# A change to a kernel

A Trainium2 kernel in raw Bass. Each change is traced through the code before it is run; then its result is given, and at the end why.

## The inputs

From the reference program:

~~~python
kernel_name = 'mk_adaln_ffn_d1_seqx_r4_6b18a5'
_drawn_inputs = setup_inputs
def setup_inputs(seed: int=0):
    np.random.seed(seed)
    _w = jnp.asarray
    def _rec_inputs():
        import jax
        import jax.numpy as jnp
        _rk = jax.random.key(seed)
        x = -0.000125 + 0.9999 * jax.random.normal(jax.random.fold_in(_rk, 1), (8, 256, 1024), jnp.float32)
        _lenS = 256 - jax.random.randint(jax.random.fold_in(_rk, 7), (8,), 0, max(1, 256 // 4) + 1, jnp.int32)
        _lenS2 = 256 - jax.random.randint(jax.random.fold_in(_rk, 8), (8,), 0, max(1, 256 // 4) + 1, jnp.int32)
        itok_B_3_7 = jax.random.randint(jax.random.fold_in(_rk, 11), (8,), 3, 8, jnp.int32)
        return (x, itok_B_3_7)
    x, itok_B_3_7 = _rec_inputs()
    def _L0_cond_setup():
        import jax, jax.numpy as jnp
        import numpy as np
        MAX_LORAS, OUT, IN = (8, 1024, 1024)
        B, S = (4, 512)
        key = jax.random.key(seed)
        k1, k2, k3 = jax.random.split(key, 3)
        x = jax.random.normal(k1, (B, S, IN), dtype=jnp.float32)
        weight = jax.random.normal(k2, (MAX_LORAS, OUT, IN), dtype=jnp.float32) * 0.02
        adapter_ids = jax.random.randint(k3, (B,), 0, MAX_LORAS, dtype=jnp.int32)
        return {'x': x, 'weight': weight, 'adapter_ids': adapter_ids}
    _L0_cond_all = _L0_cond_setup()
    _L0_cond_in = {k: v for k, v in _L0_cond_all.items() if k in ('weight',)}
    del _L0_cond_all
    def _L0_ffn_setup():
        import jax, jax.numpy as jnp
        import numpy as np
        NUM_EXPERTS = 4
        HIDDEN = 1024
        RANK = 8
        ALPHA = 8.0
        SCALE = ALPHA / RANK
        key = jax.random.key(seed)
        ks = jax.random.split(key, 6)
        B, T, H, E, R = (4, 1024, HIDDEN, NUM_EXPERTS, RANK)
        x = jax.random.normal(ks[0], (B, T, H), dtype=jnp.float32)
        W_up = jax.random.normal(ks[1], (H, H), dtype=jnp.float32) / np.sqrt(H)
        gate_w = jax.random.normal(ks[2], (E, H), dtype=jnp.float32) / np.sqrt(H)
        expert_bias = jnp.zeros((E,), dtype=jnp.float32)
        lora_A = jax.random.normal(ks[3], (E, R, H), dtype=jnp.float32) / np.sqrt(H)
        lora_B = jax.random.normal(ks[4], (E, H, R), dtype=jnp.float32) * 0.01
        return {'x': x, 'W_up': W_up, 'gate_w': gate_w, 'expert_bias': expert_bias, 'lora_A': lora_A, 'lora_B': lora_B}
    _L0_ffn_all = _L0_ffn_setup()
    _L0_ffn_in = {k: v for k, v in _L0_ffn_all.items() if k in ('W_up', 'gate_w', 'expert_bias', 'lora_A', 'lora_B')}
    del _L0_ffn_all
    return {'x': x, 'itok_B_3_7': itok_B_3_7, 'L0_cond_weight': _L0_cond_in['weight'], 'L0_ffn_W_up': _L0_ffn_in['W_up'], 'L0_ffn_gate_w': _L0_ffn_in['gate_w'], 'L0_ffn_expert_bias': _L0_ffn_in['expert_bias'], 'L0_ffn_lora_A': _L0_ffn_in['lora_A'], 'L0_ffn_lora_B': _L0_ffn_in['lora_B']}
def setup_inputs(seed=0):
    import zlib
    import numpy as np
    out = dict(_drawn_inputs(seed))
    spreads = {'L0_ffn_expert_bias': (0.0, 0.8)}
    factors = {'L0_ffn_gate_w': 4.311, 'L0_ffn_lora_A': 3.694, 'L0_ffn_lora_B': 3.695}
    for name, (base, spread) in spreads.items():
        noise = np.random.default_rng([zlib.crc32(name.encode()), seed]).standard_normal(out[name].shape)
        drawn = base * np.exp(spread * noise) if base else spread * noise
        out[name] = jnp.asarray(drawn.astype(out[name].dtype))
    for name, factor in factors.items():
        out[name] = (out[name] * factor).astype(out[name].dtype)
    return out
~~~

## The kernel

This version passes the check below. Parts that the changes do not touch are left out, as marked.

~~~python
from contextlib import ExitStack
import concourse.bass as bass
from concourse import mybir
P = 128
F32 = mybir.dt.float32
F32R = mybir.dt.float32r
ALU = mybir.AluOpType
AX_X = mybir.AxisListType.X
A11, S1, A12, A22, S2, S3, S4 = range(7)
A21 = S1
B11, B21, B22, T1, T2, T3, T4 = range(7)
B12 = T4
def build(nc, xT, x, ids, w, w_up, gl, lora_b, bias, out):
    B, S, H = x.shape
    KC = H // P
    OC = H // P
    T = S // P
    A = w.shape[0] // OC
    E = bias.shape[1]
    ER = lora_b.shape[0]
    R = ER // E
    GL = ER + E
    Q = OC // 2
    HALF = H // 2
    RAWS = 7
    RING = 4
    AHEAD = 3
    HALVES = 2
    HK = KC // HALVES
    QUARTERS = 4
    QK = KC // QUARTERS
    XQ = 4
    XK = KC // XQ
    XD = 2
    XS = KC // XD
    UNITS = 8
    PLAIN = 2
    PARTS = 7
    SUMS = 5
    STEPS = 9
    WARM = 18
    BLOCKS = B * OC
# ... lines 43 to 48 left out
    def splits_after(b):
        done = [n for c in range(OC) for n in splits_at(b, c)]
        return range(done[-1] + 1, min((b + 1) * OC + AHEAD, BLOCKS))
    UNIT_AT = {(0, 5): 0, (0, 6): 1, (0, 7): 2}
    UNITS_AFTER = range(3, UNITS)
    parts_before = [4 * min(b, PLAIN) + PARTS * max(b - PLAIN, 0) for b in range(B + 1)]
    rows_before = [4 * min(b, PLAIN) + 8 * max(b - PLAIN, 0) for b in range(B + 1)]
    sums_before = [SUMS * max(b - PLAIN, 0) for b in range(B + 1)]
    products_before = [PARTS * max(b - PLAIN, 0) for b in range(B + 1)]
    with ExitStack() as ctx:
        spot = (nc.sbuf_base + 31) // 32 * 32
        def place(shape):
            nonlocal spot
            at, n = spot, 4
            for d in shape[1:]:
                n *= d
            spot += (n + 31) // 32 * 32
            assert spot <= nc.sbuf_top, (spot, nc.sbuf_top)
            return at
        def sb(name, shape, dt=F32):
            return nc.alloc_sbuf_tensor_at(name, shape, dt, offset=place(shape))
        def sb_over(first, second, shape):
            at = place(shape)
            return (nc.alloc_sbuf_tensor_at(first, shape, F32, offset=at),
                    nc.alloc_sbuf_tensor_at(second, shape, F32R, offset=at))
        w_raw, w_lo = sb_over("w_raw", "w_lo", [P, RAWS, KC * P])
        w_hi = sb("w_hi", [P, RING, KC * P], F32R)
        x_at = place([P, 2, KC, S])
        x_raw = nc.alloc_sbuf_tensor_at("x_raw", [P, 2, KC, S], F32, offset=x_at)
        x_hilo = nc.alloc_sbuf_tensor_at("x_hilo", [P, 2, KC, S], F32R, offset=x_at)
        up_stage, up_hi = sb_over("up_stage", "up_hi", [P, PARTS, Q, HALF])
        up_raw, up_lo = sb_over("up_raw", "up_lo", [P, PARTS, Q, HALF])
        y_at = place([P, PARTS, Q, 2, P])
        y_raw = nc.alloc_sbuf_tensor_at("y_raw", [P, PARTS, Q, 2, P], F32, offset=y_at)
        y_parts = nc.alloc_sbuf_tensor_at("y_parts", [P, PARTS, Q, 2, P], F32R, offset=y_at)
        y_slot = Q * 2 * P * 4
        gl_raw = nc.alloc_sbuf_tensor_at("gl_raw", [P, 3 * Q, GL], F32, offset=y_at + S2 * y_slot)
        lb_raw = nc.alloc_sbuf_tensor_at("lb_raw", [P, H], F32, offset=y_at + S3 * y_slot)
        warm_f = nc.alloc_sbuf_tensor_at("warm_f", [P, 2 * S], F32, offset=y_at + S4 * y_slot)
        warm = nc.alloc_sbuf_tensor_at("warm", [P, 2 * S], F32R, offset=y_at + S4 * y_slot)
        small = sb("small", [P, 2, S])
        rows = sb("rows", [P, T, H])
        gl_parts = sb("gl_parts", [P, 3 * Q, 2 * GL], F32R)
        lb_parts = sb("lb_parts", [P, H], F32R)
        bias_sb = sb("bias_sb", [P, E])
        rank = sb("rank", [P, E])
        eye_f, eye = sb_over("eye_f", "eye", [P, P])
        fold_f, fold = sb_over("fold_f", "fold", [P, GL])
        g_hi = sb("g_hi", [P, T, P], F32R)
        g_lo = sb("g_lo", [P, T, P], F32R)
        lg = sb("lg", [P, T, E])
        lmax = sb("lmax", [P, T])
        top = sb("top", [P, T, E])
        score = sb("score", [P, T, E])
        smax = sb("smax", [P, T])
        pick = sb("pick", [P, T, E])
        zm = sb("zm", [P, T, ER])
        z_parts = sb("z_parts", [P, T, P], F32R)
        zT = sb("zT", [P, T, P], F32R)
        def bank(name):
            return ctx.enter_context(nc.psum_tensor(name, [P, 512], F32))
        ps_y = [bank(f"ps_y{i}") for i in range(2)]
        ps_u, ps_v, ps_p, ps_l = (bank(f"ps_{n}") for n in ("u", "v", "p", "l"))
        ps_g, ps_z = bank("ps_g"), bank("ps_z")
        ps_plain = {(0, 0): ps_u, (0, 1): ps_v, (1, 0): ps_p, (1, 1): ps_l}
        def sem(name):
            return ctx.enter_context(nc.semaphore(name))
        x_raw_in = [sem(f"x_raw_in{d}") for d in range(XD)]
# ... lines 117 to 120 left out
        gl_in = sem("gl_in")
# ... lines 122 to 130 left out
        up_hi_ready = sem("up_hi_ready")
        up_ready = sem("up_ready")
        t_sum = sem("t_sum")
        t_hi_ready = sem("t_hi_ready")
        t_ready = sem("t_ready")
        gl_sum = sem("gl_sum")
        gl_hi_ready = sem("gl_hi_ready")
        gl_ready = sem("gl_ready")
# ... lines 139 to 144 left out
        y_full_ready = sem("y_full_ready")
        y_sum = sem("y_sum")
        y_hi_ready = sem("y_hi_ready")
        y_ready = sem("y_ready")
        product_done = sem("product_done")
        g_done = sem("g_done")
        g_small_ready = sem("g_small_ready")
        g_full_ready = sem("g_full_ready")
        g_hi_ready = sem("g_hi_ready")
        g_ready = sem("g_ready")
        z_done = sem("z_done")
        z_step = sem("z_step")
        z_parts_ready = sem("z_parts_ready")
        zt_done = sem("zt_done")
        zt_ready = sem("zt_ready")
        out_done = sem("out_done")
        row_step = sem("row_step")
        stored = [sem(f"stored{t}") for t in range(T)]
        block = ctx.enter_context(nc.Block())
        def quarter_of(u):
            r, j, h = u // 4, u // 2 % 2, u % 2
            return ((B11, B12), (B21, B22))[r][h], slice(2 * j, 2 * j + 2), (r, h, j)
        def pair(j):
            return slice(2 * j, 2 * j + 2)
        T_ORDER = (T3, T1, T2, T4)
        def t_count(q, j):
            return 2 * T_ORDER.index(q) + j + 1
        SUM_ORDER = (T3, T2, T1, T4)
        def t_sum_count(q, j):
            return 2 * SUM_ORDER.index(q) + j + 1
        @block.sync
        def _(sp):
# ... lines 177 to 195 left out
                             ).then_inc(up_raw_in[u], 16)
            def load_stage(q, r, h):
                for j in range(2):
                    sp.dma_start(up_stage[:, q, pair(j), :], w_up[r, h, j, :, :].rearrange("p (i n) -> p i n", i=2)
                                 ).then_inc(stage_in[q], 16)
            def load_rows(b):
                for t in range(T):
                    if b > 0:
                        sp.wait_ge(stored[t], b * 16)
                    sp.dma_start(rows[:, t, :], x[b, t * P:(t + 1) * P, :]).then_inc(rows_in[t], 16)
# ... lines 206 to 261 left out
        def _(pool):
# ... lines 263 to 273 left out
            for e in range(E):
                pool.memset(rank[:, e:e + 1], float(E - e)).then_inc(rank_ready, 1)
            pool.wait_ge(gl_in, 16)
            pool.tensor_tensor(gl_raw[:, 2 * Q:3 * Q, :], gl_raw[:, Q:2 * Q, :], gl_raw[:, 0:Q, :], ALU.subtract
                               ).then_inc(gl_sum, 1)
            pool.wait_ge(gl_hi_ready, 1)
            pool.tensor_tensor(gl_parts[:, :, GL:2 * GL], gl_raw[:, :, :], gl_parts[:, :, 0:GL].bitcast(F32),
                               ALU.subtract).then_inc(gl_ready, 1)
        @block.scalar
        def _(act):
            def x_hi(b, q):
                act.wait_ge(x_raw_in[q * XD // XQ], (b + 1) * 16)
                ks = slice(q * XK, (q + 1) * XK)
                act.copy(x_hilo[:, 0, ks, :], x_raw[:, 1, ks, :]).then_inc(x_hi_ready, 1)
# ... lines 288 to 299 left out
            def unit_hi(u):
                q, ks, _ = quarter_of(u)
                act.wait_ge(up_raw_in[u], 16)
                act.copy(up_hi[:, q, ks, :], up_raw[:, q, ks, :]).then_inc(up_hi_ready, 1)
            def t_hi(q):
                for j in range(2):
                    act.wait_ge(t_sum, t_sum_count(q, j))
                    act.copy(up_hi[:, q, pair(j), :], up_raw[:, q, pair(j), :]).then_inc(t_hi_ready, 1)
            def y_small(b, c):
                act.wait_ge(block_done, b * OC + c + 1)
                act.copy(small[:, c % 2, :], ps_y[c % 2][:, S:2 * S]).then_inc(y_small_ready, 1)
            def y_hi_part(p):
                act.copy(y_parts[:, p, :, 0, :], y_raw[:, p, :, 1, :]).then_inc(y_hi_ready, 1)
# ... lines 313 to 320 left out
            def z_back(b):
                for t in range(T):
                    act.wait_ge(zt_done, b * T + t + 1)
                    act.copy(zT[:, t, :], ps_y[t][:, 0:P]).then_inc(zt_ready, 1)
            def constants():
                act.wait_ge(gl_sum, 1)
                act.copy(gl_parts[:, :, 0:GL], gl_raw[:, :, :]).then_inc(gl_hi_ready, 1)
                act.wait_ge(lb_in, 4 * 16)
                act.copy(lb_parts[:, :], lb_raw[:, :]).then_inc(lb_hi_ready, 1)
                act.wait_ge(eye_step, 5)
                act.copy(eye[:, :], eye_f[:, :]).then_inc(eye_ready, 1)
                act.copy(fold[:, :], fold_f[:, :]).then_inc(eye_ready, 1)
            def first_product(b):
# ... lines 334 to 372 left out
            def strassen(b):
# ... lines 374 to 379 left out
                y_hi_part(A22)
                y_hi_part(S4)
                if b + 1 < B:
                    x_hi(b + 1, 0)
                    x_hi(b + 1, 1)
                g_parts(b)
                if b + 1 < B:
                    x_hi(b + 1, 2)
                    x_hi(b + 1, 3)
                z_back(b)
                for n in splits_after(b):
                    w_hi_part(n)
# ... lines 392 to 410 left out
        def _(dve):
            def x_lo(b, q):
                dve.wait_ge(x_hi_ready, b * XQ + q + 1)
                ks = slice(q * XK, (q + 1) * XK)
                dve.tensor_tensor(x_hilo[:, 1, ks, :], x_raw[:, 1, ks, :], x_hilo[:, 0, ks, :].bitcast(F32),
                                  ALU.subtract).then_inc(x_ready, 1)
# ... lines 417 to 421 left out
            def w_lo_part(n):
                for h in range(HALVES):
                    dve.wait_ge(w_hi_ready, n * QUARTERS + (h + 1) * (QUARTERS // HALVES))
                    part = slice(h * HK * P, (h + 1) * HK * P)
                    dve.tensor_tensor(w_lo[:, n % RAWS, part], w_raw[:, n % RAWS, part],
                                      w_hi[:, n % RING, part].bitcast(F32), ALU.subtract
                                      ).then_inc(w_ready, QUARTERS // HALVES)
            def unit_lo(u):
                q, ks, _ = quarter_of(u)
                dve.wait_ge(up_hi_ready, u + 1)
                dve.tensor_tensor(up_lo[:, q, ks, :], up_raw[:, q, ks, :], up_hi[:, q, ks, :].bitcast(F32),
                                  ALU.subtract).then_inc(up_ready, 1)
            def t_raw(q, j):
                ks = pair(j)
                if q == T3:
                    dve.wait_ge(stage_in[T1], 32)
                    dve.wait_ge(stage_in[T3], 32)
                    ins = dve.tensor_tensor(up_raw[:, T3, ks, :], up_stage[:, T1, ks, :], up_stage[:, T3, ks, :],
                                            ALU.subtract)
                elif q == T2:
                    dve.wait_ge(stage_in[T2], 32)
                    dve.wait_ge(t_sum, t_sum_count(T3, j))
                    ins = dve.tensor_tensor(up_raw[:, T2, ks, :], up_raw[:, T3, ks, :], up_stage[:, T2, ks, :],
                                            ALU.add)
                elif q == T1:
                    dve.wait_ge(t_sum, t_sum_count(T2, j))
                    ins = dve.tensor_tensor(up_raw[:, T1, ks, :], up_stage[:, T1, ks, :], up_raw[:, T2, ks, :],
                                            ALU.subtract)
                else:
                    dve.wait_ge(stage_in[T4], 32)
                    ins = dve.tensor_tensor(up_raw[:, T4, ks, :], up_stage[:, T4, ks, :], up_raw[:, T2, ks, :],
                                            ALU.subtract)
                ins.then_inc(t_sum, 1)
            def t_lo(q, j):
                dve.wait_ge(t_hi_ready, t_count(q, j))
                dve.tensor_tensor(up_lo[:, q, pair(j), :], up_raw[:, q, pair(j), :],
                                  up_hi[:, q, pair(j), :].bitcast(F32), ALU.subtract).then_inc(t_ready, 1)
            def lora_b_lo():
                dve.wait_ge(lb_hi_ready, 1)
                dve.tensor_tensor(lb_parts[2 * ER:P, :], lb_raw[2 * ER:P, :], lb_parts[2 * ER:P, :].bitcast(F32),
                                  ALU.subtract).then_inc(lb_ready, 1)
            def y_full(b, c):
                p = A11 if c < Q else A12
# ... lines 465 to 469 left out
            def y_add(to, a, c, op, ks=slice(0, Q)):
                dve.tensor_tensor(y_raw[:, to, ks, 1, :], y_raw[:, a, ks, 1, :], y_raw[:, c, ks, 1, :], op
                                  ).then_inc(y_sum, 1)
            def y_lo_part(b, n, p):
                dve.wait_ge(y_hi_ready, parts_before[b] + n)
                dve.tensor_tensor(y_parts[:, p, :, 1, :], y_raw[:, p, :, 1, :], y_parts[:, p, :, 0, :].bitcast(F32),
                                  ALU.subtract).then_inc(y_ready, 1)
            def add_row(b, t, j, ps, after=0):
                part = slice(j * HALF, (j + 1) * HALF)
                if after:
                    dve.wait_ge(row_step, rows_before[b] + after)
                dve.tensor_tensor(rows[:, t, part], ps[:, :], rows[:, t, part], ALU.add).then_inc(row_step, 1)
            def g_full(b):
                dve.wait_ge(g_small_ready, b + 1)
                dve.tensor_tensor(small[0:2 * GL, 1, :].rearrange("p (t n) -> p t n", t=T),
                                  ps_g[0:2 * GL, :].rearrange("p (t j n) -> p t j n", t=T, j=2)[:, :, 0, :],
                                  small[0:2 * GL, 0, :].rearrange("p (t n) -> p t n", t=T), ALU.add
                                  ).then_inc(g_full_ready, 1)
            def g_lo_part(b):
                dve.wait_ge(g_hi_ready, b + 1)
                dve.tensor_tensor(g_lo[0:2 * GL, :, :], small[0:2 * GL, 1, :].rearrange("p (t n) -> p t n", t=T),
                                  g_hi[0:2 * GL, :, :].bitcast(F32), ALU.subtract).then_inc(g_ready, 1)
            def choose(b):
                def link(i, ins):
                    ins.then_inc(z_step, 1)
                    dve.wait_ge(z_step, b * (STEPS - 1) + i)
                if b == 0:
                    dve.wait_ge(bias_in, 16)
                    dve.wait_ge(rank_ready, E)
                z = ps_z[:, 0:T * GL].rearrange("p (t n) -> p t n", t=T)
                wide = [P, T, E]
                dve.wait_ge(z_done, b + 1)
                link(1, dve.tensor_tensor(lg[:, :, :], z[:, :, ER:GL], bias_sb[:, :].unsqueeze(1).to_broadcast(wide),
                                          ALU.add))
                link(2, dve.reduce_max(lmax[:, :], lg[:, :, :], AX_X))
                link(3, dve.tensor_tensor(top[:, :, :], lg[:, :, :], lmax[:, :].unsqueeze(2).to_broadcast(wide),
                                          ALU.is_ge))
                link(4, dve.tensor_tensor(score[:, :, :], top[:, :, :], rank[:, :].unsqueeze(1).to_broadcast(wide),
                                          ALU.mult))
                link(5, dve.reduce_max(smax[:, :], score[:, :, :], AX_X))
                link(6, dve.tensor_tensor(pick[:, :, :], score[:, :, :], smax[:, :].unsqueeze(2).to_broadcast(wide),
                                          ALU.is_equal))
                for t in range(T):
                    ins = dve.tensor_tensor(zm[:, t, :].rearrange("p (e r) -> p e r", r=R),
                                            z[:, t, 0:ER].rearrange("p (e r) -> p e r", r=R),
                                            pick[:, t, :].unsqueeze(2).to_broadcast([P, E, R]), ALU.mult)
                link(7, ins)
                quads = z_parts[:, :, :].rearrange("p t (k j n) -> p t k j n", k=2, j=2)
                for t in range(T):
                    twice = zm[:, t, :].unsqueeze(1).to_broadcast([P, 2, ER])
                    ins = dve.tensor_copy(quads[:, t, :, 0, :], twice)
                link(8, ins)
                for t in range(T):
                    twice = zm[:, t, :].unsqueeze(1).to_broadcast([P, 2, ER])
                    dve.tensor_tensor(quads[:, t, :, 1, :], twice, quads[:, t, :, 0, :].bitcast(F32), ALU.subtract
                                      ).then_inc(z_parts_ready, 1)
            def first_product(b):
                for c in range(OC):
                    if c == OC - 1 and b >= PLAIN:
                        dve.wait_ge(y_full_ready, b * OC + c)
                        y_add(S2, A22, S3, ALU.subtract, slice(0, Q - 1))
                    y_full(b, c)
                    if c == 3 and b >= PLAIN:
# ... lines 533 to 553 left out
            def plain(b):
# ... lines 555 to 570 left out
                g_lo_part(b)
                for q in range(XQ):
                    x_lo(b + 1, q)
                choose(b)
                for n in splits_after(b):
                    w_lo_part(n)
                for i, (t, j) in enumerate(((0, 0), (0, 1), (1, 0), (1, 1))):
                    dve.wait_ge(rows_in[t], (b + 1) * 16)
                    dve.wait_ge(out_done, b * 4 + i + 1)
                    add_row(b, t, j, ps_plain[t, j])
            def strassen(b):
                dve.wait_ge(y_full_ready, (b + 1) * OC)
                y_add(S2, A22, S3, ALU.subtract, slice(Q - 1, Q))
# ... lines 584 to 588 left out
                y_lo_part(b, 3, S2)
                dve.wait_ge(rows_in[0], (b + 1) * 16)
                dve.wait_ge(product_done, products_before[b] + 1)
                add_row(b, 0, 0, ps_u)
                y_lo_part(b, 4, A12)
                y_lo_part(b, 5, S1)
                y_lo_part(b, 6, A22)
                y_lo_part(b, 7, S4)
                dve.wait_ge(rows_in[1], (b + 1) * 16)
                dve.wait_ge(product_done, products_before[b] + 2)
                add_row(b, 1, 1, ps_v)
                if b == PLAIN:
                    t_lo(T4, 1)
                dve.wait_ge(product_done, products_before[b] + 3)
                add_row(b, 1, 0, ps_u)
                if b + 1 < B:
                    x_lo(b + 1, 0)
                    x_lo(b + 1, 1)
                g_full(b)
                g_lo_part(b)
                if b + 1 < B:
                    x_lo(b + 1, 2)
                    x_lo(b + 1, 3)
                choose(b)
                dve.wait_ge(product_done, products_before[b] + 5)
                add_row(b, 1, 1, ps_u, after=2)
                for n in splits_after(b):
                    w_lo_part(n)
                lora_before = PLAIN * 4 + (b - PLAIN) * 4
                dve.wait_ge(out_done, lora_before + 1)
                add_row(b, 1, 1, ps_l, after=4)
                dve.wait_ge(out_done, lora_before + 2)
                add_row(b, 0, 0, ps_p, after=1)
                dve.wait_ge(out_done, lora_before + 3)
                add_row(b, 1, 0, ps_v, after=3)
                dve.wait_ge(out_done, lora_before + 4)
                dve.wait_ge(product_done, products_before[b] + 7)
                add_row(b, 0, 1, ps_u)
            dve.memset(warm_f[:, :], 0.0).then_inc(warm_step, 1)
            dve.wait_ge(warm_step, 1)
            dve.tensor_copy(warm[:, :], warm_f[:, :]).then_inc(warm_ready, 1)
# ... lines 630 to 645 left out
        def _(pe):
            def warm_up():
                pe.wait_ge(warm_ready, 1)
                for _ in range(WARM):
                    pe.matmul(ps_y[0][:, :], warm[:, 0:P], warm[:, :], start=True, stop=True)
            def first_product(b):
                for c in range(OC):
                    n = b * OC + c
                    if n >= 2:
                        pe.wait_ge(y_full_ready, n - 1)
                    for k in range(KC):
                        if n == 0 and k % QK == 0:
                            pe.wait_ge(w_ready, k // QK + 1)
                        elif k % HK == 0:
# ... lines 660 to 665 left out
                        last = pe.matmul(ps_y[c % 2][:, S:2 * S], w_lo[:, n % RAWS, cols], x_hilo[:, 0, k, :],
                                         start=False, stop=(k == KC - 1))
                    last.then_inc(block_done, 1)
            def quarter(ps, p, q, k, start, stop):
                pe.matmul(ps[:, :], y_parts[:, p, k, 0, :], up_hi[:, q, k, :], start=start, stop=False,
                          skip_group_check=True)
                pe.matmul(ps[:, :], y_parts[:, p, k, 0, :], up_lo[:, q, k, :], start=False, stop=False,
                          skip_group_check=True)
                return pe.matmul(ps[:, :], y_parts[:, p, k, 1, :], up_hi[:, q, k, :], start=False, stop=stop,
                                 skip_group_check=True)
            def gates(b):
                if b == 0:
                    pe.wait_ge(gl_ready, 1)
                n = 0
                for t, p, m in ((0, A11, 0), (0, A12, 1), (1, S1, 0), (1, A22, 1 if b < PLAIN else 2)):
                    for k in range(Q):
                        last = pe.matmul(ps_g[0:2 * GL, t * 2 * P:(t + 1) * 2 * P], gl_parts[:, m * Q + k, :],
                                         y_parts[:, p, k, :, :].rearrange("p j n -> p (j n)"),
                                         start=(n == 0), stop=False, skip_group_check=True)
                        n += 1
                last.then_inc(g_done, 1)
# ... lines 687 to 699 left out
                              ).then_inc(zt_done, 1)
            def add_lora(b, t, j, ps, start=False):
                pe.wait_ge(zt_ready, b * T + t + 1)
                pe.matmul(ps[:, :], zT[:, t, :], lb_parts[:, j * HALF:(j + 1) * HALF],
                          start=start, stop=True, skip_group_check=True).then_inc(out_done, 1)
            def plain(b):
                def term(t, j, c):
                    left = ((A11, A12), (A21, A22))[t][c // Q]
                    right = ((B11, B12), (B21, B22))[c // Q][j]
                    quarter(ps_plain[t, j], left, right, c % Q, c == 0, False)
# ... lines 710 to 734 left out
                add_lora(b, 1, 1, ps_plain[1, 1])
            def product(b, n, ps, p, q, start, stop=False):
                for k in range(Q):
                    last = quarter(ps, p, q, k, start and k == 0, stop and k == Q - 1)
                    if n == 6 and k == 1:
                        transpose_z(b)
                last.then_inc(product_done, 1)
            def strassen(b):
                y_before = parts_before[b]
                rows_done = rows_before[b]
                first = b == PLAIN
                pe.wait_ge(y_ready, y_before + 1)
                product(b, 1, ps_u, A11, B11, True)
                pe.wait_ge(y_ready, y_before + 2)
                if first:
                    pe.wait_ge(t_ready, t_count(T3, 1))
# ... lines 751 to 753 left out
                if first:
                    pe.wait_ge(t_ready, t_count(T2, 1))
                product(b, 3, ps_u, S2, T2, False)
                pe.wait_ge(y_ready, y_before + 6)
                gates(b)
                product(b, 4, ps_p, A12, B21, True)
                logits(b)
                pe.wait_ge(row_step, rows_done + 3)
                product(b, 5, ps_u, S1, T1, False)
                if first:
                    pe.wait_ge(t_ready, t_count(T4, 1))
                pe.wait_ge(row_step, rows_done + 2)
                product(b, 6, ps_v, A22, T4, False)
                add_lora(b, 1, 1, ps_l, True)
                add_lora(b, 0, 0, ps_p)
                add_lora(b, 1, 0, ps_v)
                pe.wait_ge(row_step, rows_done + 4)
                add_lora(b, 0, 1, ps_u)
                pe.wait_ge(y_ready, y_before + 7)
                product(b, 7, ps_u, S4, B22, False, True)
            warm_up()
# ... lines 775 to 780 left out
def kernel(x, itok_B_3_7, L0_cond_weight, L0_ffn_W_up, L0_ffn_gate_w, L0_ffn_expert_bias, L0_ffn_lora_A,
# ... lines 782 to 785 left out
    x, ids, w, w_up, gate_w, bias, lora_a, lora_b = (np.asarray(a) for a in (
        x, itok_B_3_7, L0_cond_weight, L0_ffn_W_up, L0_ffn_gate_w, L0_ffn_expert_bias, L0_ffn_lora_A,
        L0_ffn_lora_B))
    B, S, H = x.shape
    A = w.shape[0]
    E, R, _ = lora_a.shape
    C = H // P
# ... lines 793 to 804 left out
    args = {k: nc.dram_tensor(f"{k}_dram", a.shape, mybir.dt.from_np(a.dtype), kind="ExternalInput").ap()
            for k, a in arrays.items()}
    out = nc.dram_tensor("out_dram", x.shape, F32, kind="ExternalOutput").ap()
# ... lines 808 to 811 left out
~~~

## The check

Each version is built for the chip and then run in the instruction-level simulator with its race detector on. The run must end, and the outputs must be finite and agree with the reference within bounds. A version can fail by a data race, a semaphore race, a deadlock, NaN or inf, wrong values, a read of memory that it has not written, or a refusal by the build. The simulator fills memory that was never written with NaN and refuses most reads of bytes that still belong to an earlier tile. The race detector takes semaphore waits and drains, with what follows from them, as order. Queue order serves between TensorE's matmuls and transposes, except in the row-tile case below; on another engine it does not order a compute instruction's write after an earlier compute instruction's read, whatever the distance. It also counts as data races, when nothing orders them, two engines on one PSUM bank and 32-partition quadrant, reads included; two matmuls from different row tiles of one tiling mode into one bank and quadrant; and two Pool instructions in which different Q7 cores both read or both write the same 16 partitions, the cores being counted from each operand's start partition. A wait on an engine's compute instruction covers its earlier compute instructions. Most reads of SBUF or PSUM bytes last written under another tensor's name are refused, padding included.

## Change 1, to the kernel above

~~~diff
--- before.py
+++ after.py
@@ -35,6 +35,10 @@
     XS = KC // XD
     UNITS = 8
     PLAIN = 2
+    QUART = HALF // 2
+    GATED = (B11, B21, T2, T3)
+    GATES = ((B11, 0), (B21, 1), (T2, 1), (T3, 2))
+    THIN = (B22, T1, T4)
     PARTS = 7
     SUMS = 5
     STEPS = 9
@@ -54,6 +58,7 @@
     parts_before = [4 * min(b, PLAIN) + PARTS * max(b - PLAIN, 0) for b in range(B + 1)]
     rows_before = [4 * min(b, PLAIN) + 8 * max(b - PLAIN, 0) for b in range(B + 1)]
     sums_before = [SUMS * max(b - PLAIN, 0) for b in range(B + 1)]
+    gates_before = [5 * max(b - PLAIN, 0) for b in range(B + 1)]
     products_before = [PARTS * max(b - PLAIN, 0) for b in range(B + 1)]
     with ExitStack() as ctx:
         spot = (nc.sbuf_base + 31) // 32 * 32
@@ -76,7 +81,8 @@
         x_at = place([P, 2, KC, S])
         x_raw = nc.alloc_sbuf_tensor_at("x_raw", [P, 2, KC, S], F32, offset=x_at)
         x_hilo = nc.alloc_sbuf_tensor_at("x_hilo", [P, 2, KC, S], F32R, offset=x_at)
-        up_stage, up_hi = sb_over("up_stage", "up_hi", [P, PARTS, Q, HALF])
+        wide_stage, wide_hi = sb_over("wide_stage", "wide_hi", [P, len(GATED), Q, HALF + 2 * GL])
+        thin_stage, thin_hi = sb_over("thin_stage", "thin_hi", [P, PARTS - len(GATED), Q, HALF])
         up_raw, up_lo = sb_over("up_raw", "up_lo", [P, PARTS, Q, HALF])
         y_at = place([P, PARTS, Q, 2, P])
         y_raw = nc.alloc_sbuf_tensor_at("y_raw", [P, PARTS, Q, 2, P], F32, offset=y_at)
@@ -88,29 +94,38 @@
         warm = nc.alloc_sbuf_tensor_at("warm", [P, 2 * S], F32R, offset=y_at + S4 * y_slot)
         small = sb("small", [P, 2, S])
         rows = sb("rows", [P, T, H])
-        gl_parts = sb("gl_parts", [P, 3 * Q, 2 * GL], F32R)
         lb_parts = sb("lb_parts", [P, H], F32R)
         bias_sb = sb("bias_sb", [P, E])
         rank = sb("rank", [P, E])
         eye_f, eye = sb_over("eye_f", "eye", [P, P])
         fold_f, fold = sb_over("fold_f", "fold", [P, GL])
-        g_hi = sb("g_hi", [P, T, P], F32R)
-        g_lo = sb("g_lo", [P, T, P], F32R)
+        g_at = [place([P, T, P]) for _ in range(2)]
+        g_hi = nc.alloc_sbuf_tensor_at("g_hi", [P, T, P], F32R, offset=g_at[0])
+        g_kept = nc.alloc_sbuf_tensor_at("g_kept", [P, 2, 2 * GL], F32, offset=g_at[0])
+        z_parts = nc.alloc_sbuf_tensor_at("z_parts", [P, T, P], F32R, offset=g_at[0])
+        g_lo = nc.alloc_sbuf_tensor_at("g_lo", [P, T, P], F32R, offset=g_at[1])
+        g_sum = nc.alloc_sbuf_tensor_at("g_sum", [P, T, 2 * GL], F32, offset=g_at[1])
         lg = sb("lg", [P, T, E])
         lmax = sb("lmax", [P, T])
         top = sb("top", [P, T, E])
         score = sb("score", [P, T, E])
         smax = sb("smax", [P, T])
         pick = sb("pick", [P, T, E])
+        zg = nc.alloc_sbuf_tensor_at("zg", [P, T, GL], F32, offset=g_at[1] + T * 2 * GL * 4)
         zm = sb("zm", [P, T, ER])
-        z_parts = sb("z_parts", [P, T, P], F32R)
         zT = sb("zT", [P, T, P], F32R)
         def bank(name):
             return ctx.enter_context(nc.psum_tensor(name, [P, 512], F32))
         ps_y = [bank(f"ps_y{i}") for i in range(2)]
-        ps_u, ps_v, ps_p, ps_l = (bank(f"ps_{n}") for n in ("u", "v", "p", "l"))
-        ps_g, ps_z = bank("ps_g"), bank("ps_z")
-        ps_plain = {(0, 0): ps_u, (0, 1): ps_v, (1, 0): ps_p, (1, 1): ps_l}
+        def banks(name):
+            return ctx.enter_context(nc.psum_tensor(name, [P, 2, 512], F32))
+        ps_u, ps_v, ps_p = (banks(f"ps_{n}") for n in ("u", "v", "p"))
+        ps_plain = {(0, 0): ps_u[:, 0, :], (0, 1): ps_u[:, 1, :], (1, 0): ps_v[:, 0, :], (1, 1): ps_v[:, 1, :]}
+        ps_g, ps_z = ps_p[:, 0, :], ps_p[:, 1, :]
+        def out_cols(ps):
+            return ps[:, :, 0:QUART]
+        def gate_out(ps):
+            return ps[:, 1, QUART:QUART + 2 * GL]
         def sem(name):
             return ctx.enter_context(nc.semaphore(name))
         x_raw_in = [sem(f"x_raw_in{d}") for d in range(XD)]
@@ -152,6 +167,7 @@
         g_full_ready = sem("g_full_ready")
         g_hi_ready = sem("g_hi_ready")
         g_ready = sem("g_ready")
+        g_step = sem("g_step")
         z_done = sem("z_done")
         z_step = sem("z_step")
         z_parts_ready = sem("z_parts_ready")
@@ -161,6 +177,12 @@
         row_step = sem("row_step")
         stored = [sem(f"stored{t}") for t in range(T)]
         block = ctx.enter_context(nc.Block())
+        def up_hi(q, ks, cols=slice(0, HALF)):
+            return wide_hi[:, GATED.index(q), ks, cols] if q in GATED else thin_hi[:, THIN.index(q), ks, cols]
+        def up_stage(q, ks):
+            return (wide_stage[:, GATED.index(q), ks, 0:HALF] if q in GATED else thin_stage[:, THIN.index(q), ks, :])
+        def gate_cols(q, ks, first=0, stop=2 * GL):
+            return wide_hi[:, GATED.index(q), ks, HALF + first:HALF + stop]
         def quarter_of(u):
             r, j, h = u // 4, u // 2 % 2, u % 2
             return ((B11, B12), (B21, B22))[r][h], slice(2 * j, 2 * j + 2), (r, h, j)
@@ -196,7 +218,7 @@
                              ).then_inc(up_raw_in[u], 16)
             def load_stage(q, r, h):
                 for j in range(2):
-                    sp.dma_start(up_stage[:, q, pair(j), :], w_up[r, h, j, :, :].rearrange("p (i n) -> p i n", i=2)
+                    sp.dma_start(up_stage(q, pair(j)), w_up[r, h, j, :, :].rearrange("p (i n) -> p i n", i=2)
                                  ).then_inc(stage_in[q], 16)
             def load_rows(b):
                 for t in range(T):
@@ -276,9 +298,10 @@
             pool.wait_ge(gl_in, 16)
             pool.tensor_tensor(gl_raw[:, 2 * Q:3 * Q, :], gl_raw[:, Q:2 * Q, :], gl_raw[:, 0:Q, :], ALU.subtract
                                ).then_inc(gl_sum, 1)
-            pool.wait_ge(gl_hi_ready, 1)
-            pool.tensor_tensor(gl_parts[:, :, GL:2 * GL], gl_raw[:, :, :], gl_parts[:, :, 0:GL].bitcast(F32),
-                               ALU.subtract).then_inc(gl_ready, 1)
+            for n, (q, m) in enumerate(GATES):
+                pool.wait_ge(gl_hi_ready, n + 1)
+                pool.tensor_tensor(gate_cols(q, slice(0, Q), GL), gl_raw[:, m * Q:(m + 1) * Q, :],
+                                   gate_cols(q, slice(0, Q), 0, GL).bitcast(F32), ALU.subtract).then_inc(gl_ready, 1)
         @block.scalar
         def _(act):
             def x_hi(b, q):
@@ -300,11 +323,11 @@
             def unit_hi(u):
                 q, ks, _ = quarter_of(u)
                 act.wait_ge(up_raw_in[u], 16)
-                act.copy(up_hi[:, q, ks, :], up_raw[:, q, ks, :]).then_inc(up_hi_ready, 1)
+                act.copy(up_hi(q, ks), up_raw[:, q, ks, :]).then_inc(up_hi_ready, 1)
             def t_hi(q):
                 for j in range(2):
                     act.wait_ge(t_sum, t_sum_count(q, j))
-                    act.copy(up_hi[:, q, pair(j), :], up_raw[:, q, pair(j), :]).then_inc(t_hi_ready, 1)
+                    act.copy(up_hi(q, pair(j)), up_raw[:, q, pair(j), :]).then_inc(t_hi_ready, 1)
             def y_small(b, c):
                 act.wait_ge(block_done, b * OC + c + 1)
                 act.copy(small[:, c % 2, :], ps_y[c % 2][:, S:2 * S]).then_inc(y_small_ready, 1)
@@ -323,8 +346,11 @@
                     act.wait_ge(zt_done, b * T + t + 1)
                     act.copy(zT[:, t, :], ps_y[t][:, 0:P]).then_inc(zt_ready, 1)
             def constants():
-                act.wait_ge(gl_sum, 1)
-                act.copy(gl_parts[:, :, 0:GL], gl_raw[:, :, :]).then_inc(gl_hi_ready, 1)
+                act.wait_ge(gl_in, 16)
+                for q, m in GATES:
+                    if m == 2:
+                        act.wait_ge(gl_sum, 1)
+                    act.copy(gate_cols(q, slice(0, Q), 0, GL), gl_raw[:, m * Q:(m + 1) * Q, :]).then_inc(gl_hi_ready, 1)
                 act.wait_ge(lb_in, 4 * 16)
                 act.copy(lb_parts[:, :], lb_raw[:, :]).then_inc(lb_hi_ready, 1)
                 act.wait_ge(eye_step, 5)
@@ -380,12 +406,8 @@
                 y_hi_part(A22)
                 y_hi_part(S4)
                 if b + 1 < B:
-                    x_hi(b + 1, 0)
-                    x_hi(b + 1, 1)
-                g_parts(b)
-                if b + 1 < B:
-                    x_hi(b + 1, 2)
-                    x_hi(b + 1, 3)
+                    for q in range(XQ):
+                        x_hi(b + 1, q)
                 z_back(b)
                 for n in splits_after(b):
                     w_hi_part(n)
@@ -429,33 +451,33 @@
             def unit_lo(u):
                 q, ks, _ = quarter_of(u)
                 dve.wait_ge(up_hi_ready, u + 1)
-                dve.tensor_tensor(up_lo[:, q, ks, :], up_raw[:, q, ks, :], up_hi[:, q, ks, :].bitcast(F32),
+                dve.tensor_tensor(up_lo[:, q, ks, :], up_raw[:, q, ks, :], up_hi(q, ks).bitcast(F32),
                                   ALU.subtract).then_inc(up_ready, 1)
             def t_raw(q, j):
                 ks = pair(j)
                 if q == T3:
                     dve.wait_ge(stage_in[T1], 32)
                     dve.wait_ge(stage_in[T3], 32)
-                    ins = dve.tensor_tensor(up_raw[:, T3, ks, :], up_stage[:, T1, ks, :], up_stage[:, T3, ks, :],
+                    ins = dve.tensor_tensor(up_raw[:, T3, ks, :], up_stage(T1, ks), up_stage(T3, ks),
                                             ALU.subtract)
                 elif q == T2:
                     dve.wait_ge(stage_in[T2], 32)
                     dve.wait_ge(t_sum, t_sum_count(T3, j))
-                    ins = dve.tensor_tensor(up_raw[:, T2, ks, :], up_raw[:, T3, ks, :], up_stage[:, T2, ks, :],
+                    ins = dve.tensor_tensor(up_raw[:, T2, ks, :], up_raw[:, T3, ks, :], up_stage(T2, ks),
                                             ALU.add)
                 elif q == T1:
                     dve.wait_ge(t_sum, t_sum_count(T2, j))
-                    ins = dve.tensor_tensor(up_raw[:, T1, ks, :], up_stage[:, T1, ks, :], up_raw[:, T2, ks, :],
+                    ins = dve.tensor_tensor(up_raw[:, T1, ks, :], up_stage(T1, ks), up_raw[:, T2, ks, :],
                                             ALU.subtract)
                 else:
                     dve.wait_ge(stage_in[T4], 32)
-                    ins = dve.tensor_tensor(up_raw[:, T4, ks, :], up_stage[:, T4, ks, :], up_raw[:, T2, ks, :],
+                    ins = dve.tensor_tensor(up_raw[:, T4, ks, :], up_stage(T4, ks), up_raw[:, T2, ks, :],
                                             ALU.subtract)
                 ins.then_inc(t_sum, 1)
             def t_lo(q, j):
                 dve.wait_ge(t_hi_ready, t_count(q, j))
                 dve.tensor_tensor(up_lo[:, q, pair(j), :], up_raw[:, q, pair(j), :],
-                                  up_hi[:, q, pair(j), :].bitcast(F32), ALU.subtract).then_inc(t_ready, 1)
+                                  up_hi(q, pair(j)).bitcast(F32), ALU.subtract).then_inc(t_ready, 1)
             def lora_b_lo():
                 dve.wait_ge(lb_hi_ready, 1)
                 dve.tensor_tensor(lb_parts[2 * ER:P, :], lb_raw[2 * ER:P, :], lb_parts[2 * ER:P, :].bitcast(F32),
@@ -478,7 +500,8 @@
                 part = slice(j * HALF, (j + 1) * HALF)
                 if after:
                     dve.wait_ge(row_step, rows_before[b] + after)
-                dve.tensor_tensor(rows[:, t, part], ps[:, :], rows[:, t, part], ALU.add).then_inc(row_step, 1)
+                dve.tensor_tensor(rows[:, t, part].rearrange("p (h n) -> p h n", h=2), ps, rows[:, t, part].rearrange("p (h n) -> p h n", h=2),
+                                  ALU.add).then_inc(row_step, 1)
             def g_full(b):
                 dve.wait_ge(g_small_ready, b + 1)
                 dve.tensor_tensor(small[0:2 * GL, 1, :].rearrange("p (t n) -> p t n", t=T),
@@ -489,16 +512,14 @@
                 dve.wait_ge(g_hi_ready, b + 1)
                 dve.tensor_tensor(g_lo[0:2 * GL, :, :], small[0:2 * GL, 1, :].rearrange("p (t n) -> p t n", t=T),
                                   g_hi[0:2 * GL, :, :].bitcast(F32), ALU.subtract).then_inc(g_ready, 1)
-            def choose(b):
+            def choose(b, z):
                 def link(i, ins):
                     ins.then_inc(z_step, 1)
                     dve.wait_ge(z_step, b * (STEPS - 1) + i)
                 if b == 0:
                     dve.wait_ge(bias_in, 16)
                     dve.wait_ge(rank_ready, E)
-                z = ps_z[:, 0:T * GL].rearrange("p (t n) -> p t n", t=T)
                 wide = [P, T, E]
-                dve.wait_ge(z_done, b + 1)
                 link(1, dve.tensor_tensor(lg[:, :, :], z[:, :, ER:GL], bias_sb[:, :].unsqueeze(1).to_broadcast(wide),
                                           ALU.add))
                 link(2, dve.reduce_max(lmax[:, :], lg[:, :, :], AX_X))
@@ -526,6 +547,8 @@
             def first_product(b):
                 for c in range(OC):
                     if c == OC - 1 and b >= PLAIN:
+                        if b == PLAIN:
+                            dve.wait_ge(gl_ready, len(GATES))
                         dve.wait_ge(y_full_ready, b * OC + c)
                         y_add(S2, A22, S3, ALU.subtract, slice(0, Q - 1))
                     y_full(b, c)
@@ -571,13 +594,14 @@
                 g_lo_part(b)
                 for q in range(XQ):
                     x_lo(b + 1, q)
-                choose(b)
+                dve.wait_ge(z_done, b + 1)
+                choose(b, ps_z[:, 0:T * GL].rearrange("p (t n) -> p t n", t=T))
                 for n in splits_after(b):
                     w_lo_part(n)
                 for i, (t, j) in enumerate(((0, 0), (0, 1), (1, 0), (1, 1))):
                     dve.wait_ge(rows_in[t], (b + 1) * 16)
                     dve.wait_ge(out_done, b * 4 + i + 1)
-                    add_row(b, t, j, ps_plain[t, j])
+                    add_row(b, t, j, ps_plain[t, j].rearrange("p (h n) -> p h n", h=2))
             def strassen(b):
                 dve.wait_ge(y_full_ready, (b + 1) * OC)
                 y_add(S2, A22, S3, ALU.subtract, slice(Q - 1, Q))
@@ -589,41 +613,48 @@
                 y_lo_part(b, 3, S2)
                 dve.wait_ge(rows_in[0], (b + 1) * 16)
                 dve.wait_ge(product_done, products_before[b] + 1)
-                add_row(b, 0, 0, ps_u)
+                dve.tensor_copy(g_kept[:, 0, :], gate_out(ps_u)).then_inc(g_step, 1)
+                add_row(b, 0, 0, out_cols(ps_u))
                 y_lo_part(b, 4, A12)
                 y_lo_part(b, 5, S1)
                 y_lo_part(b, 6, A22)
                 y_lo_part(b, 7, S4)
                 dve.wait_ge(rows_in[1], (b + 1) * 16)
                 dve.wait_ge(product_done, products_before[b] + 2)
-                add_row(b, 1, 1, ps_v)
+                dve.tensor_copy(g_kept[:, 1, :], gate_out(ps_v)).then_inc(g_step, 1)
+                add_row(b, 1, 1, out_cols(ps_v))
                 if b == PLAIN:
                     t_lo(T4, 1)
                 dve.wait_ge(product_done, products_before[b] + 3)
-                add_row(b, 1, 0, ps_u)
+                dve.wait_ge(g_step, gates_before[b] + 2)
+                dve.tensor_tensor(g_sum[:, 1, :], gate_out(ps_u), g_kept[:, 1, :], ALU.add).then_inc(g_step, 1)
+                add_row(b, 1, 0, out_cols(ps_u))
                 if b + 1 < B:
                     x_lo(b + 1, 0)
                     x_lo(b + 1, 1)
-                g_full(b)
-                g_lo_part(b)
+                dve.wait_ge(product_done, products_before[b] + 4)
+                dve.tensor_tensor(g_sum[:, 0, :], gate_out(ps_p), g_kept[:, 0, :], ALU.add).then_inc(g_step, 1)
+                dve.wait_ge(g_step, gates_before[b] + 4)
+                dve.tensor_tensor(zg[:, :, :], g_sum[:, :, 0:GL], g_sum[:, :, GL:2 * GL], ALU.add).then_inc(g_step, 1)
+                dve.wait_ge(g_step, gates_before[b] + 5)
+                choose(b, zg[:, :, :])
                 if b + 1 < B:
                     x_lo(b + 1, 2)
                     x_lo(b + 1, 3)
-                choose(b)
                 dve.wait_ge(product_done, products_before[b] + 5)
-                add_row(b, 1, 1, ps_u, after=2)
+                add_row(b, 1, 1, out_cols(ps_u), after=2)
                 for n in splits_after(b):
                     w_lo_part(n)
                 lora_before = PLAIN * 4 + (b - PLAIN) * 4
                 dve.wait_ge(out_done, lora_before + 1)
-                add_row(b, 1, 1, ps_l, after=4)
+                add_row(b, 1, 1, ps_y[1][:, :].rearrange("p (h n) -> p h n", h=2), after=4)
                 dve.wait_ge(out_done, lora_before + 2)
-                add_row(b, 0, 0, ps_p, after=1)
+                add_row(b, 0, 0, out_cols(ps_p), after=1)
                 dve.wait_ge(out_done, lora_before + 3)
-                add_row(b, 1, 0, ps_v, after=3)
+                add_row(b, 1, 0, out_cols(ps_v), after=3)
                 dve.wait_ge(out_done, lora_before + 4)
                 dve.wait_ge(product_done, products_before[b] + 7)
-                add_row(b, 0, 1, ps_u)
+                add_row(b, 0, 1, out_cols(ps_u))
             dve.memset(warm_f[:, :], 0.0).then_inc(warm_step, 1)
             dve.wait_ge(warm_step, 1)
             dve.tensor_copy(warm[:, :], warm_f[:, :]).then_inc(warm_ready, 1)
@@ -653,6 +684,8 @@
                     n = b * OC + c
                     if n >= 2:
                         pe.wait_ge(y_full_ready, n - 1)
+                    if c == 1 and b > PLAIN:
+                        pe.wait_ge(row_step, rows_before[b] - 3)
                     for k in range(KC):
                         if n == 0 and k % QK == 0:
                             pe.wait_ge(w_ready, k // QK + 1)
@@ -666,20 +699,30 @@
                         last = pe.matmul(ps_y[c % 2][:, S:2 * S], w_lo[:, n % RAWS, cols], x_hilo[:, 0, k, :],
                                          start=False, stop=(k == KC - 1))
                     last.then_inc(block_done, 1)
+            def quarter_wide(ps, p, q, k, start, stop, gated):
+                for y, up, more in ((0, up_hi, 2 * GL), (0, None, 0), (1, up_hi, GL)):
+                    for h in range(2):
+                        end = (h + 1) * QUART + (more if h == 1 and gated else 0)
+                        cols = slice(h * QUART, end)
+                        last = pe.matmul(ps[:, h, 0:end - h * QUART], y_parts[:, p, k, y, :],
+                                         up_lo[:, q, k, cols] if up is None else up(q, k, cols),
+                                         start=start and y == 0 and up is not None, stop=stop and y == 1,
+                                         skip_group_check=True)
+                return last
             def quarter(ps, p, q, k, start, stop):
-                pe.matmul(ps[:, :], y_parts[:, p, k, 0, :], up_hi[:, q, k, :], start=start, stop=False,
+                pe.matmul(ps, y_parts[:, p, k, 0, :], up_hi(q, k), start=start, stop=False,
                           skip_group_check=True)
-                pe.matmul(ps[:, :], y_parts[:, p, k, 0, :], up_lo[:, q, k, :], start=False, stop=False,
+                pe.matmul(ps, y_parts[:, p, k, 0, :], up_lo[:, q, k, :], start=False, stop=False,
                           skip_group_check=True)
-                return pe.matmul(ps[:, :], y_parts[:, p, k, 1, :], up_hi[:, q, k, :], start=False, stop=stop,
+                return pe.matmul(ps, y_parts[:, p, k, 1, :], up_hi(q, k), start=False, stop=stop,
                                  skip_group_check=True)
             def gates(b):
                 if b == 0:
-                    pe.wait_ge(gl_ready, 1)
+                    pe.wait_ge(gl_ready, 2)
                 n = 0
-                for t, p, m in ((0, A11, 0), (0, A12, 1), (1, S1, 0), (1, A22, 1 if b < PLAIN else 2)):
+                for t, p, q in ((0, A11, B11), (0, A12, B21), (1, A21, B11), (1, A22, B21)):
                     for k in range(Q):
-                        last = pe.matmul(ps_g[0:2 * GL, t * 2 * P:(t + 1) * 2 * P], gl_parts[:, m * Q + k, :],
+                        last = pe.matmul(ps_g[0:2 * GL, t * 2 * P:(t + 1) * 2 * P], gate_cols(q, k),
                                          y_parts[:, p, k, :, :].rearrange("p j n -> p (j n)"),
                                          start=(n == 0), stop=False, skip_group_check=True)
                         n += 1
@@ -700,8 +743,15 @@
                               ).then_inc(zt_done, 1)
             def add_lora(b, t, j, ps, start=False):
                 pe.wait_ge(zt_ready, b * T + t + 1)
-                pe.matmul(ps[:, :], zT[:, t, :], lb_parts[:, j * HALF:(j + 1) * HALF],
+                pe.matmul(ps, zT[:, t, :], lb_parts[:, j * HALF:(j + 1) * HALF],
                           start=start, stop=True, skip_group_check=True).then_inc(out_done, 1)
+            def add_lora_wide(b, t, j, ps):
+                pe.wait_ge(zt_ready, b * T + t + 1)
+                for h in range(2):
+                    first = j * HALF + h * QUART
+                    last = pe.matmul(ps[:, h, 0:QUART], zT[:, t, :], lb_parts[:, first:first + QUART],
+                                     start=False, stop=True, skip_group_check=True)
+                last.then_inc(out_done, 1)
             def plain(b):
                 def term(t, j, c):
                     left = ((A11, A12), (A21, A22))[t][c // Q]
@@ -735,7 +785,7 @@
                 add_lora(b, 1, 1, ps_plain[1, 1])
             def product(b, n, ps, p, q, start, stop=False):
                 for k in range(Q):
-                    last = quarter(ps, p, q, k, start and k == 0, stop and k == Q - 1)
+                    last = quarter_wide(ps, p, q, k, start and k == 0, stop and k == Q - 1, n in (1, 2, 3, 4))
                     if n == 6 and k == 1:
                         transpose_z(b)
                 last.then_inc(product_done, 1)
@@ -743,6 +793,9 @@
                 y_before = parts_before[b]
                 rows_done = rows_before[b]
                 first = b == PLAIN
+                if first:
+                    pe.wait_ge(row_step, rows_done)
+                    pe.wait_ge(gl_ready, len(GATES))
                 pe.wait_ge(y_ready, y_before + 1)
                 product(b, 1, ps_u, A11, B11, True)
                 pe.wait_ge(y_ready, y_before + 2)
@@ -754,21 +807,22 @@
                 if first:
                     pe.wait_ge(t_ready, t_count(T2, 1))
                 product(b, 3, ps_u, S2, T2, False)
-                pe.wait_ge(y_ready, y_before + 6)
-                gates(b)
+                pe.wait_ge(y_ready, y_before + 4)
                 product(b, 4, ps_p, A12, B21, True)
-                logits(b)
+                pe.wait_ge(y_ready, y_before + 5)
                 pe.wait_ge(row_step, rows_done + 3)
                 product(b, 5, ps_u, S1, T1, False)
                 if first:
                     pe.wait_ge(t_ready, t_count(T4, 1))
                 pe.wait_ge(row_step, rows_done + 2)
+                pe.wait_ge(y_ready, y_before + 6)
                 product(b, 6, ps_v, A22, T4, False)
-                add_lora(b, 1, 1, ps_l, True)
-                add_lora(b, 0, 0, ps_p)
-                add_lora(b, 1, 0, ps_v)
+                pe.wait_ge(zt_ready, b * T + 2)
+                add_lora(b, 1, 1, ps_y[1][:, :], True)
+                add_lora_wide(b, 0, 0, ps_p)
+                add_lora_wide(b, 1, 0, ps_v)
                 pe.wait_ge(row_step, rows_done + 4)
-                add_lora(b, 0, 1, ps_u)
+                add_lora_wide(b, 0, 1, ps_u)
                 pe.wait_ge(y_ready, y_before + 7)
                 product(b, 7, ps_u, S4, B22, False, True)
             warm_up()
~~~

### Trace

**Step 1. The hunks in order.**
- Constants: QUART=256, GATED, GATES, THIN, and `gates_before` (5 per Strassen batch).
- `up_stage`/`up_hi` split into wide (4 slots, rows of 584) and thin (3 slots). `gl_parts` is dropped.
- `g_kept` and `z_parts` now overlay `g_hi`; `g_sum` and `zg` overlay `g_lo`.
- PSUM: `ps_u`, `ps_v`, `ps_p` take two banks each. `ps_g`/`ps_z` become halves of `ps_p`, and `ps_l` goes.
- New semaphore `g_step`. Helpers `up_hi()`, `up_stage()`, `gate_cols()`.
- Pool and Act: four gate pieces are written into `wide_hi`; `gl_ready` reaches 4.
- Act strassen: `g_parts` is gone and the `x_hi` calls are joined.
- DVE: `add_row` takes [P,2,256]; `choose(b, z)`; the gate sums; a `gl_ready` wait at c=7.
- PE: `quarter_wide`, `add_lora_wide`, a `row_step` wait at c=1, and new waits in strassen.

**Step 2. Space.** E=4, R=8, so ER=32 and GL=36. The passing total is 61440 (w, x) + 114688 (up) + 28672 (y) + 2048 + 8192 + 3456 + 4096 + 64 + 512 + 160 + 2048 (g) + 192 + 256 + 1024 + 1024 = 227872 bytes. The change adds 4·4·72·4=4608 and removes 3456 and 1024, giving 228000. The 224 KiB partition has 229376, so 1376 bytes remain for whatever `sbuf_base` and `sbuf_top` take. Those values are not printed. Growth is 128 bytes; a small risk stays. PSUM: 2 + 3·2 = 8 banks, exactly full.

**Step 3. Overlay extents.** A `g_at` slot has 1024 bytes. `g_kept` uses 576. `g_sum` uses 576 and `zg` sits at 576..864. They do not overlap each other.

**Step 4. Gate columns.** GATED holds 0,1,4,5 and THIN 2,3,6, so all seven indices resolve. Does a DMA into `wide_stage` touch the gate columns? It covers only `0:HALF`. Act writes columns 512..547 and Pool 548..583 under `wide_hi`, and `t_hi`/`unit_hi` write 0..511 under the same name. PE's `slice(256, 584)` therefore reads bytes last written as `wide_hi`. Pool waits for `gl_hi_ready` n+1, and Act waits for `gl_sum` before m=2, so no cycle forms. PE waits for `gl_ready` 2 in batch 0 (B11, B21) and 4 before Strassen.

**Step 5. `gl_raw` under S2.** DVE's first `y_add(S2...)` in batch 2 overwrites it. `dve.wait_ge(gl_ready, len(GATES))` covers Pool's reads, and Pool's wait on `gl_hi_ready` 4 carries Act's reads with it.

**Step 6. Matmul shapes and bits.** Half 0 writes columns 0:256 of one bank; half 1 writes at most 0:328 of the next, under 512. The start flag is set for both halves at k=0 on the first term only, before all other writes of that bank, and the widest range comes first. Product 3 adds onto product 1's gate columns with start False. Products 5 and 7 touch only 0:256. Row tiles do not differ.

**Step 7. The gate arithmetic.** With S3=A11−A21 and S2=A22−S3, the row-1 sum is A11·g0 + S2·g1 + S3·(g1−g0) = A21·g0 + A22·g1. Row 0 is A11·g0 + A12·g1. The code forms these from `ps_u`+`g_kept[1]` and `ps_p`+`g_kept[0]`; product 2's call is left out, but DVE reads `ps_v` for it. Columns 0:36 hold y_hi·g_hi + y_lo·g_hi and 36:72 hold y_hi·g_lo; `zg` adds them. Only the tiny y_lo·g_lo is absent. A selection flip from it looks improbable, though not excluded.

**Step 8. `g_step` for batches 2 and 3.** Batch 2: copies give 1 and 2; the wait for 2 precedes both sums (3, 4); wait 4, `zg` gives 5, wait 5. Batch 3 starts at 5 and repeats to 10. One engine increments. Each VectorE read-after-write has a semaphore wait; the Trainium skill says in its VectorE page that the pipeline drain gives no visibility. Each sum has one PSUM input.

**Step 9. Overlay reuse.** Plain batch: does `z_parts` overwrite `g_hi` too soon? `dve.wait_ge(z_done, b + 1)` follows PE's logits; that function's body is left out, its `z_done` being the same signal as before. Act's `g_hi` write of batch 1 comes after `z_back(0)`, whose `zt_done` wait covers PE's transposes. Batch 2: `g_kept[0]` is written after `product_done` 1, which covers batch 1's transposes. `g_sum` likewise follows logits(1). `choose(2)` writes `z_parts` after `g_step` 5, past the reads of `g_kept`. Batch 3's `g_kept` follows `product_done` 8, past transpose 2. `z_parts` is filled completely, 2·2·32=128 columns. `zg` is last read before link 7, whose wait is at once.

**Step 10. PSUM banks in Strassen.** Batch 2 begins with `row_step` 8, covering the plain readers in `ps_u` and `ps_v`, and DVE's `choose(1)` on `ps_z`. Act's read of `ps_g` is behind `g_small_ready`, which DVE awaited. The gate copy stands before its `add_row`, so `row_step` +2 covers it before product 6, and +3 covers the `ps_u` gate sum before product 5. The wait before product 3 lies in left-out lines 751 to 753. `add_lora_wide` on `ps_p` follows `zt_ready`, which descends from `choose`, after the gate read of `ps_p`.

**Step 11. `ps_y[1]` as the LoRA bank.** `pe.wait_ge(zt_ready, b * T + 2)` puts it after Act's read of both transposes. Row steps of batch 2 are 9..16, and this bank's add is 13. PE's c=1 wait in batch 3 is 16−3=13. Meanwhile c=0 uses the other bank. Batch 3 has no successor.

**Step 12. Can that wait deadlock?** DVE reaches step 13 after product 5, `w_lo_part` 24..26 and the first `out_done`. Block 26's ring slot needs block 22, already finished; the body of `w_hi_part` is left out. Transposition in product 6 needs `choose`, which needs only product 4 and `x_lo` 0 and 1. Act's joined `x_hi` calls depend on loads, not on PE's product 6. No cycle appears.

**Step 13. Removed waits.** `y_ready` +6 before gates becomes +4, +5, +6 for A12, S1, A22, matching the DVE order; +7 for S4 remains. Without `z_done`, `choose` still follows `product_done` 4, later than the last transpose. Row and `out_done` orders, (1,1), (0,0), (1,0), (0,1), match on both sides.

**Step 14. Weighing.** No fault follows from the printed lines. The riskiest new access is the LoRA matmul into `ps_y[1]`, closed by the `zt_ready` wait before it and the `row_step` 13 wait after it. Tight SBUF and the left-out lines hold the residual doubt. The forecast is a pass.

Verdict before the run: it passes the check (chance of passing: 82 in 100).

### Result

The version passed the check. It also gave the right result on a Trainium2 chip.

## Why change 1 passed

A near version failed with a data race:

~~~text
RaceCondition: Single-core race (core 0)
WRITE(y_raw_60) without proper synchronization with prior op READ(gl_raw_62) which is Pool instruction #18, but this WRITE is only synchronized with Pool instructions through #17.
Prior Instruction I-944 :  PL TensorTensor wait:S[gl_hi_ready]>=3 out=[dt.float32r@wide_hi_55_set+5220:[[9344, 128], [584, 4], [1, 36]]] in=[dt.float32@gl_raw_62_set+144:[[432, 128], [1, 144]], dt.float32@wide_hi_55_set+5184:[[9344, 128], [584, 4], [1, 36]]] op=AluOpType.subtract  update:S[gl_ready]++1
[cut]
~~~

From that version to this one:

~~~diff
--- before.py
+++ after.py
@@ -548,4 +548,6 @@
                 for c in range(OC):
                     if c == OC - 1 and b >= PLAIN:
+                        if b == PLAIN:
+                            dve.wait_ge(gl_ready, len(GATES))
                         dve.wait_ge(y_full_ready, b * OC + c)
                         y_add(S2, A22, S3, ALU.subtract, slice(0, Q - 1))
~~~

`gl_raw` lies in the S2 slot of `y_raw`. Pool now reads it in four gate pieces, and batch 2 writes the first S2 sums over it. What keeps this right is `dve.wait_ge(gl_ready, len(GATES))` before `y_add(S2, A22, S3, ALU.subtract, slice(0, Q - 1))`. Act's reads are covered too, because Pool's last piece waits for `gl_hi_ready` 4.

The near version lacks only that wait. Its message names Pool #18, waiting for `gl_hi_ready>=3` and reading `gl_raw` from element 144. That is the third piece, (T2, 1), bytes 576 to 1151. The S2 sum for k=0 writes bytes 512 to 1023 of the slot, so they overlap. The writing instruction is cut off, but the missing wait makes it likely this `y_add`. "Only synchronized through #17" fits the second piece: in batch 0 PE waits for just `gl_ready` 2, and DVE inherits no more than that. PE's wait for 4 stands in `strassen`, after the first product in which DVE writes S2.

The old kernel had one Pool split and PE waited for its `gl_ready` 1 in `gates(0)`, so DVE inherited all of it. The deciding rule comes from the message: a compute instruction's write needs proper synchronization with every earlier read of the bytes by another engine, here Pool's later pieces.

The trace in hindsight. Step 5 decided it: it found the overlay and the wait that the near version lacks.

Step 11, "Batch 3 has no successor", is false: x is (8, 256, 1024), so batches run 0 to 7. The wait still scales: at batch 4 it is 24−3=21, the fifth of batch 3's steps 17 to 24. Step 12, "needs only product 4 and `x_lo` 0 and 1", is false: DVE's queue also puts the `rows_in` waits, `y_lo_part` and earlier adds before `choose`.

Steps 7, 9, 10 and 12 lean on left-out bodies; blocks 24 to 26 in step 12 are a guess, since `splits_at` is left out. The pass settles that SBUF fits, with 1376 bytes left before base and top, and that no selection flip failed this check.

To carry over. When one read of an overlaid scratch tensor is split into several counted pieces, check that the engine that next writes those bytes waits for the last piece's count, since an inherited wait may cover only the first ones.
